# Modulated transformer layer with rotary causal attention and top-eight expert-bias mixing

A Trainium2 kernel in raw Bass, and a series of changes to it. Each change is traced through the code, then its result is given.

The attention part runs over eight KV groups of sixteen steps each: the first seven groups in an `nc.Fori` loop, the last unrolled so that feed-forward stages for the earlier of the sixteen row tiles overlap it, with a closing loop that finishes the rest. PE does the matmuls and transposes into eight named PSUM banks; operands are split into a rounded high part (ACT) and a remainder (Pool or DVE), and three matmul passes combine them. DVE does masking, row maxima, top-eight selection and the out-projection sums, ACT the exponentials and copies, Pool SBUF-only arithmetic, and SP most of the loads and the output stores. Cross-engine order is written by hand with semaphores, mostly through the helpers `Mark` (per step, unit or weight chunk), `Count` (running value) and `Tiles` (one increment per row tile, shared by whichever engine handles the tile).

## The inputs

The reference program's inputs, by name, type and shape:

~~~text
L0_attn_hidden_states: float32 [4, 512, 512]
L0_attn_Wq: float32 [4096, 512]
L0_attn_Wkr: float32 [512, 512]
L0_attn_Wdk: float32 [512, 512]
L0_attn_Wupk: float32 [512, 512]
L0_attn_Wupv: float32 [1024, 512]
L0_attn_Wo: float32 [512, 4096]
L0_ffn_router_weight: float32 [64, 512]
L0_ffn_router_bias: float32 [64]
L0_ffn_expert_bias: float32 [64, 512]
L0_c: float32 [4, 512]
L0_wmod: float32 [512, 3072]
~~~

## The kernel

This version passes the check below. Parts that the changes do not touch are left out, as marked.

~~~python
from contextlib import ExitStack
import numpy as np
import concourse.bass as bass
from concourse import mybir
F32 = mybir.dt.float32
F32R = mybir.dt.float32r
ALU = mybir.AluOpType
ACT = mybir.ActivationFunctionType
P = 128
BATCH, SEQ, HID = 4, 512, 512
HEADS, KV, HD = 32, 8, 128
GROUP = HEADS // KV
LOW = 64
ROPE_HALF = 32
EXPERTS = 64
CH = HID // P
QT = SEQ // P
TILES = BATCH * QT
STEPS = BATCH * GROUP
NOPE = HD - 2 * ROPE_HALF
KVC = NOPE + HD
CAUSAL = P * QT * (QT + 1) // 2
SCALE = 1.0 / float(np.sqrt(np.float32(HD)))
EPS = 1e-5
MASKED = -1e30
LOWEST = -3e38
CHUNKS = ["wo0", "wo1", "wo2", "wo3", "wk", "wq0", "wv", "wq1", "wq2", "wq3"]
CHUNK_STEP = {1: [0, 1], 2: [2], 3: [3], 10: [4, 5], 11: [6], 12: [7], 13: [8], 14: [9]}
HALVES = [(3, 2), (1, 0)]
FIRST_CHUNKS = CHUNKS[4:]
def q_offset(qt):
    return P * qt * (qt + 1) // 2
KEY_ORDER = [0, 1, 3, 2]
KEY_OFFSET = {0: 0, 1: 512, 3: 896, 2: 1024}
class Mark:
    def __init__(self, ctx, nc, name, per=1, stride=STEPS, start=0):
        self.sem, self.per, self.stride, self.start = ctx.enter_context(nc.semaphore(name)), per, stride, start
    def up(self, instruction):
        instruction.then_inc(self.sem, 1)
    def wait(self, engine, t, n=None):
        g, k = t
        n = self.per if n is None else n
        constant = self.start + self.per * k + n
        if isinstance(g, int):
            value = self.per * self.stride * g + constant
            if value > 0:
                engine.wait_ge(self.sem, value)
        else:
            assert constant > 0
            engine.wait_ge(self.sem, g * (self.per * self.stride) + constant)
class Count:
    def __init__(self, ctx, nc, name):
        self.sem, self.value = ctx.enter_context(nc.semaphore(name)), 0
    def up(self, instruction, by=1):
        instruction.then_inc(self.sem, by)
        self.value += by
        return self.value
    def wait(self, engine, value=None):
        engine.wait_ge(self.sem, self.value if value is None else value)
def build(nc, A, out):
    pe, act, dve, pool, sp = nc.tensor, nc.scalar, nc.vector, nc.gpsimd, nc.sync
    ctx = ExitStack()
    with ctx:
        def mark(name, per=1, stride=STEPS, start=0):
            return Mark(ctx, nc, name, per, stride, start)
        def count(name):
            return Count(ctx, nc, name)
        F_RING, W_RING = 5, 4
        base = (nc.sbuf_base + 63) // 64 * 64
        class Region:
            def __init__(self, start):
                self.at = start
            def take(self, name, shape, dt=F32):
                t = nc.alloc_sbuf_tensor_at(name, shape, dt, offset=self.at)
                self.at += (4 * int(np.prod(shape[1:])) + 31) // 32 * 32
                return t
# ... lines 77 to 93 left out
        OT = [whole.take(f"OT_{p}", [P, GROUP, SEQ], F32R) for p in ("hi", "lo")]
        PT = [whole.take(f"PT_{p}", [P, CAUSAL], F32R) for p in ("hi", "lo")]
# ... lines 96 to 157 left out
        bank = {n: ctx.enter_context(nc.psum_tensor(f"bank_{n}", [P, 512], F32))
                for n in ("ta", "tb", "s3", "s2", "s1", "q", "pv", "x")}
        wc_d = nc.dram_tensor("wc_scratch", [KV, P, CH, KVC], F32).ap()
        mod_d = nc.dram_tensor("mod_scratch", [4, BATCH, HID], F32).ap()
# ... lines 162 to 175 left out
        def load_wmod(j):
            d_wmod[j].up(sp.dma_start(wmod[j][:], wmod_v[j]), 16)
        def load_wup(n):
            if n >= 2:
                pe_comb.wait(sp, CH * (n - 1))
            d_wup[n % 2].up(sp.dma_start(wup[n % 2][:], A["wup"][n]), 16)
        def load_x(b):
            d_x[b].up(sp.dma_start(y[:, QT * b:QT * b + QT, :], x_tiles[b]), 16)
# ... lines 184 to 234 left out
        def store_modulation(j):
            act.wait_ge(dve_mod.sem, mod_done[j])
            d_mod[j % 2].up(act.dma_start(mod_d[j - 2], modrow[:, j % 2, :]), 16)
        mod_read, mod_done, gate_read = [], [], []
        def transpose_modulation():
            dve_mod.wait(pe)
            d_ident.wait(pe)
            for j in range(2):
                for c in range(CH):
                    o = (j * CH + c) * BATCH
                    mm = pe.transpose(bank["q"][:, o:o + BATCH], modrow[:, j, c * P:(c + 1) * P],
                                      ident[0:BATCH, 0:BATCH])
            pe_modT.up(mm)
            pe_modT.wait(dve)
            modT_ready.append(dve_pro.up(dve.tensor_copy(modT[:].rearrange("p j c b -> p (j c b)"),
                                                         bank["q"][:, 0:2 * CH * BATCH])))
        modT_ready = []
        def layer_norm(b):
# ... lines 253 to 262 left out
            s = slice(QT * b, QT * b + QT)
            n = pool_ln.up(pool.tensor_scalar(ve[:, s], mean_var[:, s, 1], EPS, None, ALU.add))
            pool_ln.wait(pool, n)
            n = pool_ln.up(pool.tensor_tensor(rstd[:, s], ve[:, s], power[:, s], ALU.pow))
            pool_ln.wait(dve, n)
            for j in range(QT):
                i = QT * b + j
                m = dve.tensor_scalar(y[:, i, :], y[:, i, :], mean_var[:, i, 0:1], rstd[:, i:i + 1],
                                      ALU.subtract, ALU.mult)
            dve_xn.up(m)
        def transpose_h(n):
            b, c = n // CH, n % CH
            ps = bank["s1" if n % 2 == 0 else "pv"]
            dve_xn.wait(pe, b + 1)
            if n >= 2:
# ... lines 278 to 286 left out
            dve_h.up(dve.tensor_scalar(h_raw[n % 2][:], ps[:], modT[:, 1, c, b:b + 1], modT[:, 0, c, b:b + 1],
                                       ALU.mult, ALU.add))
            dve_h.wait(act, n + 1)
            if c == 0 and b >= 2:
# ... lines 291 to 320 left out
        COMBINED = KV // 2 * CH
        COMBINE_BANKS = ["s3", "s2"] * (COMBINED // 2 - 1) + ["ta", "tb"]
        act_w = mark("act_w", 1, len(CHUNKS))
        pool_w = mark("pool_w", 1, len(CHUNKS))
        d_w = [ctx.enter_context(nc.semaphore(f"d_w{i}")) for i in range(2)]
        parts = [2 if c == "wk" else 1 for c in CHUNKS]
        FIRST = len(FIRST_CHUNKS)
        def chunk_event(i):
            return FIRST + i
        def dma_value(g, i):
            per = sum(parts[j] for j in range(i % 2, len(CHUNKS), 2))
            before = sum(parts[4 + j] for j in range(i % 2, FIRST, 2))
            local = sum(parts[j] for j in range(i % 2, i + 1, 2))
            return g * (16 * per) + 16 * (before + local)
        def first_dma_value(i):
            return 16 * sum(parts[4 + j] for j in range(i % 2, i + 1, 2))
        def chunk_load(g, name, slot, free):
            free()
            to = stage[slot]
            if name.startswith("wo"):
                src = A["wo"][bass.ts(g * GROUP + int(name[2]), P), :]
                sp.dma_start(to[:], src).then_inc(d_w[slot], 16)
            elif name.startswith("wq"):
                src = A["wq"][bass.ts(g * GROUP + int(name[2]), P), :]
                sp.dma_start(to[:], src).then_inc(d_w[slot], 16)
            elif name == "wv":
                src = wc_rows[bass.ts(g, P), :].rearrange("p (c k) -> p c k", c=CH)[:, :, NOPE:KVC]
                sp.dma_start(to[:].rearrange("p (c k) -> p c k", c=CH), src).then_inc(d_w[slot], 16)
            else:
                cols = to[:].rearrange("p (a k) -> p a k", k=2 * ROPE_HALF)
                rope = A["wkr"][bass.ts(g, P), :].rearrange("p (a k) -> p a k", k=ROPE_HALF)
                sp.dma_start(cols[:, :, 0:ROPE_HALF], rope).then_inc(d_w[slot], 16)
                nope = wc_rows[bass.ts(g, P), :].rearrange("p (c k) -> p c k", c=CH)[:, :, 0:NOPE]
                for_c = to[:].rearrange("p (c a k) -> p c a k", c=CH, a=2)[:, :, :, ROPE_HALF:2 * ROPE_HALF]
                sp.dma_start(for_c, nope.rearrange("p c (a k) -> p c a k", a=2)).then_inc(d_w[slot], 16)
        wc_rows = wc_d.rearrange("g p c k -> (g p) (c k)")
        def chunk_target(name):
            n = int(name[2]) if name[-1].isdigit() else 0
            flat = {"wo": lambda w: wo[w][:, n, :],
                    "wq": lambda w: wq[w][:, n].rearrange("p c d -> p (c d)"),
                    "wk": lambda w: wk[w][:].rearrange("p c d -> p (c d)"),
                    "wv": lambda w: wv[w][:].rearrange("p c d -> p (c d)")}[name[:2]]
            return flat(0), flat(1)
        def chunk_split(name, slot, landed, event, free):
            hi, lo = chunk_target(name)
            act.wait_ge(d_w[slot], landed)
            free()
            act_w.up(act.activation(hi, stage[slot][:], ACT.Copy))
            act_w.wait(pool, event)
            pool_w.up(pool.tensor_tensor(lo, stage[slot][:], hi.bitcast(F32), ALU.subtract))
# ... lines 371 to 400 left out
        def passes(hi_lo_a, hi_lo_b):
            return [(hi_lo_a[0], hi_lo_b[1]), (hi_lo_a[1], hi_lo_b[0]), (hi_lo_a[0], hi_lo_b[0])]
        def unit_of(t):
            return t[0], t[1] // GROUP
        def before(t, n=1):
            return t[0], t[1] - n
        def q_proj(t):
# ... lines 408 to 410 left out
            if b == 0:
                i = CHUNKS.index(f"wq{h}")
                shift = 0 if k < STEPS else 1
                pool_w.wait(pe, (g, len(CHUNKS) * (shift - 1) + chunk_event(i)), 1)
            for c in range(CH):
# ... lines 416 to 419 left out
        def q_rope(t):
            pe_qp.wait(dve, t)
            pool_q.wait(dve, before(t))
            dve.tensor_tensor(rot_c[:], bank["q"][:], cos_t[:], ALU.mult)
            dve.tensor_tensor(rot_s[0:64, :], bank["q"][64:128, :], sin_t[64:128, :], ALU.mult)
            dve_r.up(dve.tensor_tensor(rot_s[64:128, :], bank["q"][0:64, :], sin_t[0:64, :], ALU.mult))
            dve_r.wait(pool, t)
            pool_a.up(pool.tensor_tensor(rot_c[:], rot_c[:], rot_s[:], ALU.add))
        def q_split(t):
            hi, lo = qT[t[1] % 2]
            pool_a.wait(act, t)
            pe_s.wait(act, before(t, 2))
            act_q.up(act.activation(hi[:], rot_c[:], ACT.Copy))
            act_q.wait(pool, t)
            pool_q.up(pool.tensor_tensor(lo[:], rot_c[:], hi[:].bitcast(F32), ALU.subtract))
        def project(u, weights, chunk):
            g, b = u
            if b % BATCH == 0:
                shift = 0 if b < BATCH else 1
                pool_w.wait(pe, (g, len(CHUNKS) * (shift - 1) + chunk_event(CHUNKS.index(chunk))), 1)
            for c in range(CH):
                for n, (w, x) in enumerate(passes(weights, hT)):
                    mm = pe.matmul(bank["x"][:], w[:, c, :], x[:, (b % BATCH) * CH + c, :],
                                   start=(c == 0 and n == 0), stop=(c == CH - 1 and n == 2))
            return mm
        def k_proj(u):
            dve_y.wait(pe, before(u, 2))
            pe_k.up(project(u, wk, "wk"))
        def v_proj(u):
            act_kn.wait(pe, u)
            pe_v.up(project(u, wv, "wv"))
        def v_raw(u):
            pe_v.wait(act, u)
            act_k.wait(act, u)
            pool_k.wait(act, u)
            act_vraw.up(act.activation(kv_raw[:], bank["x"][:], ACT.Copy))
        def k_rope(u):
            ps = bank["x"]
            pe_k.wait(dve, u)
            dve.tensor_tensor(kv_raw[:], ps[:], cos_t[:], ALU.mult)
            dve.tensor_tensor(kv_rot[0:32, :], ps[64:96, :], sin_t[64:96, :], ALU.mult)
            dve_kr.up(dve.tensor_tensor(kv_rot[64:96, :], ps[0:32, :], sin_t[0:32, :], ALU.mult))
            dve_kr.wait(pool, u)
            pool_ka.up(pool.tensor_tensor(kv_raw[:], kv_raw[:], kv_rot[:], ALU.add))
        def k_nope(u):
            pool_ka.wait(act, u)
            act.activation(kv_raw[32:64, :], bank["x"][32:64, :], ACT.Copy)
            act_kn.up(act.activation(kv_raw[96:128, :], bank["x"][96:128, :], ACT.Copy))
        def k_split(u):
            act_kn.wait(act, u)
            pe_s.wait(act, (u[0], GROUP * u[1] - 1))
            act_k.up(act.activation(kT[0][:], kv_raw[:], ACT.Copy))
            act_k.wait(pool, u)
            pool_k.up(pool.tensor_tensor(kT[1][:], kv_raw[:], kT[0][:].bitcast(F32), ALU.subtract))
        def v_transpose(u):
            act_vraw.wait(pe, u)
            for j in range(QT):
                mm = pe.transpose(bank["x"][:, j * P:(j + 1) * P], kv_raw[:, j * P:(j + 1) * P], ident[:])
            pe_vt.up(mm)
        v_flat = [w[:].rearrange("p j d -> p (j d)") for w in v]
        def v_split_hi(u):
            pe_vt.wait(act, u)
            pe_pv.wait(act, (u[0], GROUP * u[1] - 1))
            act_v.up(act.activation(v_flat[0], bank["x"][:], ACT.Copy))
        def v_split_lo(u):
            act_v.wait(dve, u)
            dve_v.up(dve.tensor_tensor(v_flat[1], bank["x"][:], v_flat[0].bitcast(F32), ALU.subtract))
        score_bank = {3: bank["s3"][:, 0:512], 2: bank["s2"][:, 0:384], 1: bank["s1"][:, 0:256],
                      0: bank["s1"][:, 256:384]}
        QUERY_ORDER = [3, 2, 1, 0]
        def scores(t, middle=lambda: None):
            pool_q.wait(pe, t)
            if t[1] % GROUP == 0:
                pool_k.wait(pe, unit_of(t))
            dve_s.wait(pe, before(t))
            for qt in QUERY_ORDER:
                for n, (q, k) in enumerate(passes(qT[t[1] % 2], kT)):
                    mm = pe.matmul(score_bank[qt], q[:, qt * P:(qt + 1) * P], k[:, 0:(qt + 1) * P],
                                   start=(n == 0), stop=(n == 2))
                pe_s.up(mm)
                if qt == 2:
                    middle()
        def row(t, qt):
            return probs[t[1] % 2][:, q_offset(qt):q_offset(qt + 1)]
        def mask_and_max(t, half):
            m = t[1] % 2
            for qt in HALVES[half]:
                if qt:
                    pe_s.wait(dve, t, 4 if qt == 1 else 4 - qt)
                    dve.memset(wait_slot[:, qt:qt + 1], 0.0)
                ins = dve.tensor_tensor_reduce(row(t, qt), score_bank[qt], mask[:, SEQ - (qt + 1) * P:], 1.0, LOWEST,
                                               ALU.add, ALU.max, row_max[m][:, qt:qt + 1])
            dve_s.up(ins)
            dve_s.wait(dve, t, half + 1)
            cols = slice(HALVES[half][1], HALVES[half][0] + 1)
            dve_nm.up(dve.tensor_scalar(neg_max[m][:, cols], row_max[m][:, cols], -SCALE, None, ALU.mult))
        def exponentials(t, half):
            m = t[1] % 2
            dve_nm.wait(act, t, half + 1)
            for qt in HALVES[half]:
                ins = act.activation(row(t, qt), row(t, qt), ACT.Exp, bias=neg_max[m][:, qt:qt + 1], scale=SCALE,
                                     accum_out=row_sum[m][:, qt:qt + 1])
            act_exp.up(ins)
        def invert_sums(t, half):
            m = t[1] % 2
            cols = slice(HALVES[half][1], HALVES[half][0] + 1)
            act_exp.wait(dve, t, half + 1)
            dve_ri.up(dve.reciprocal(row_inv[m][:, cols], row_sum[m][:, cols]))
        def normalise(t, half):
            dve_ri.wait(act, t, half + 1)
            for qt in HALVES[half]:
                ins = act.activation(row(t, qt), row(t, qt), ACT.Copy, scale=row_inv[t[1] % 2][:, qt:qt + 1])
            if half:
                act_norm.up(ins)
        T_PARTS = [("ta", [0]), ("tb", [1, 3]), ("ta", [2])]
# ... lines 535 to 547 left out
        def part_range(n):
            keys = T_PARTS[n][1]
            start = KEY_OFFSET[keys[0]]
            return start, sum((QT - kb) * P for kb in keys)
        def split_part(t, n):
            at, size = part_range(n)
            pe_t.wait(act, t, n + 1)
            act_t.up(act.activation(PT[0][:, at:at + size], bank[T_PARTS[n][0]][:, 0:size], ACT.Copy))
            act_t.wait(dve, t, n + 1)
            dve_t.up(dve.tensor_tensor(PT[1][:, at:at + size], bank[T_PARTS[n][0]][:, 0:size],
                                       PT[0][:, at:at + size].bitcast(F32), ALU.subtract))
        def values(t, first_unit=False):
            h = t[1] % GROUP
            dve_t.wait(pe, t)
            if h == 0:
                dve_v.wait(pe, unit_of(t))
                dve_y.wait(pe, before(unit_of(t)), 3)
            else:
                dve_o.wait(pe, before(t))
            for kb in KEY_ORDER:
                for n, (a, p) in enumerate(passes(v, PT)):
                    mm = pe.matmul(bank["pv"][:, kb * P:SEQ], a[:, kb, :],
                                   p[:, KEY_OFFSET[kb]:KEY_OFFSET[kb] + (QT - kb) * P],
                                   start=(kb == 0 and n == 0), stop=(kb == KEY_ORDER[-1] and n == 2))
            pe_pv.up(mm)
        def o_split_hi(t):
            pe_pv.wait(act, t)
            act_o.up(act.activation(OT[0][:, t[1] % GROUP, :], bank["pv"][:], ACT.Copy))
        def o_split_lo(t):
            h = t[1] % GROUP
            act_o.wait(dve, t)
            dve_o.up(dve.tensor_tensor(OT[1][:, h, :], bank["pv"][:], OT[0][:, h, :].bitcast(F32), ALU.subtract))
        def out_proj(u, last=False, tiles=range(QT)):
            dve_o.wait(pe, (u[0], GROUP * u[1] + GROUP - 1))
            if u[1] == 0:
                pool_w.wait(pe, (u[0], chunk_event(3)), 1)
            for j in tiles:
                ps = bank["pv" if j % 2 == 0 else "x"]
                if j == 1 and not last:
                    dve_v.wait(pe, (u[0], u[1] + 1))
                if j >= 2:
                    dve_y.wait(pe, u, j - 1)
                if last:
                    pe.matmul(ps[:], ident[:], y[:, TILES - QT + j, :], start=True, stop=False)
                for h in range(GROUP):
                    for n, (o, w) in enumerate(passes(OT, wo)):
                        mm = pe.matmul(ps[:], o[:, h, j * P:(j + 1) * P], w[:, h, :],
                                       start=(h == 0 and n == 0 and not last), stop=(h == GROUP - 1 and n == 2))
                pe_op.up(mm)
        def add_out(u, tiles=range(QT)):
            for j in tiles:
                ps = bank["pv" if j % 2 == 0 else "x"]
                i = (u[1] % BATCH) * QT + j
                pe_op.wait(dve, u, j + 1)
                dve_y.up(dve.tensor_tensor(y[:, i, :], ps[:], y[:, i, :], ALU.add))
        def gate_out(j):
            ps = bank["pv" if j % 2 == 0 else "x"]
            pe_op.wait(dve, last_unit, j + 1)
            if j == 0:
                d_rows[BATCH - 1].wait(dve, 64)
            dve_y.up(dve.tensor_tensor(y[:, TILES - QT + j, :], ps[:], gate1[BATCH - 1][:], ALU.mult))
        final, last_unit = (KV - 1, STEPS - 1), (KV - 1, BATCH - 1)
        class Tiles:
            def __init__(self, name):
                self.sem = ctx.enter_context(nc.semaphore(name))
            def up(self, instruction):
                instruction.then_inc(self.sem, 1)
            def wait(self, engine, i):
                if i >= 0:
                    engine.wait_ge(self.sem, min(i, TILES - 1) + 1)
        (gated, x1, stat, aggregated, with_eps, root, normed, scaled, shifted, transposed, h2T_copy, logits_done,
         bias, minus_max, exp_done, top_done, replaced, chosen, weighed, wT, wT_copy, mix_done, mixed, gated2,
         out_done) = (Tiles(f"f_{n}") for n in (
             "gated", "x1", "stat", "aggregated", "with_eps", "root", "normed", "scaled", "shifted", "transposed",
             "h2T", "logits", "bias", "minus_max", "exp", "top", "replaced", "chosen", "weighed", "wT", "wT_copy",
             "mix", "mixed", "gated2", "out"))
        d_xin, d_router = count("d_xin"), count("d_router")
        d_rows = [count(f"d_rows{b}") for b in range(BATCH)]
        d_out = [count(f"d_out{i}") for i in range(F_RING)]
        x_rows = A["x"].rearrange("(i p) n -> i p n", p=P)
        out_rows = out.rearrange("(i p) n -> i p n", p=P)
        def real(stage):
            def run(i, *args):
                if 0 <= i < TILES:
                    stage(i, *args)
            return run
        @real
        def ffn_load(i):
            b = i // QT
            if i == 0:
                pool_w.wait(sp, (KV - 1, chunk_event(3)), 1)
                pe_qp.wait(sp, (KV - 1, GROUP - 1))
                d_router.up(sp.dma_start(experts[:], A["eb"]), 16)
                d_router.up(sp.dma_start(router[:], A["rw"]), 16)
                d_router.up(sp.dma_start(router_bias[:], A["rb"].broadcast_to([P, EXPERTS])), 16)
            x1.wait(sp, i - 1)
            d_xin.up(sp.dma_start(x_in[:], x_rows[i]), 16)
            if i % QT == 0:
                load_rows(b + 1)
        def load_rows(b):
            if b < BATCH:
                pe_qp.wait(sp, (KV - 1, GROUP * b + GROUP - 1))
                for n, tiles in enumerate((gate1, shift2, scale2, gate2)):
                    d_rows[b].up(sp.dma_start(tiles[b][:], mod_d[n, b:b + 1, :].broadcast_to([P, HID])), 16)
        @real
        def ffn_gate(i):
            b, j = i // QT, i % QT
            if b == BATCH - 1:
                return
            d_rows[b].wait(pool, 64)
            dve_y.wait(pool, (KV - 1, b), j + 1)
            gated.up(pool.tensor_tensor(y[:, i, :], y[:, i, :], gate1[b][:], ALU.mult))
        @real
        def ffn_x1(i):
            if i < TILES - QT:
                gated.wait(dve, i)
            else:
                dve_y.wait(dve, last_unit, i - (TILES - QT) + 1)
            d_xin.wait(dve, 16 * (i + 1))
            x1.up(dve.tensor_tensor(y[:, i, :], y[:, i, :], x_in[:], ALU.add))
        @real
        def ffn_stats(i):
            m = i % F_RING
            x1.wait(dve, i)
            mixed.wait(dve, i - F_RING)
            stat.up(dve.bn_stats(bn6[m][:], y[:, i, :]))
            stat.wait(dve, i)
            aggregated.up(dve.bn_aggr(small[m][:, 0:2], bn6[m][:]))
            aggregated.wait(pool, i)
            with_eps.up(pool.tensor_scalar(small[m][:, 2:3], small[m][:, 1:2], EPS, None, ALU.add))
            with_eps.wait(pool, i)
            root.up(pool.tensor_tensor(small[m][:, 3:4], small[m][:, 2:3], minus_half[:], ALU.pow))
        @real
        def ffn_norm(i, with_pool=True):
            b, m = i // QT, i % F_RING
            if i % QT == 0:
                d_rows[b].wait(dve, 64)
            if i in (0, F_RING - 1):
                pe_qp.wait(dve, (KV - 1, (2 if i == 0 else 3) * GROUP - 1))
            if i >= F_RING:
                d_out[m].wait(dve, 16 * (i // F_RING))
            mean, rstd_i = small[m][:, 0:1], small[m][:, 3:4]
            if with_pool:
                root.wait(dve, i)
                normed.up(dve.tensor_scalar(h2[m][:], y[:, i, :], mean, rstd_i, ALU.subtract, ALU.mult))
                normed.wait(pool, i)
                scaled.up(pool.tensor_tensor(h2[m][:], h2[m][:], scale2[b][:], ALU.mult))
                scaled.wait(pool, i)
                shifted.up(pool.tensor_tensor(h2[m][:], h2[m][:], shift2[b][:], ALU.add))
            else:
                aggregated.wait(dve, i)
                scaled.up(dve.scalar_tensor_tensor(out=h2[m][:], in0=y[:, i, :], scalar=mean, in1=scale2[b][:],
                                                   op0=ALU.subtract, op1=ALU.mult))
                root.wait(dve, i)
                scaled.wait(dve, i)
                shifted.up(dve.scalar_tensor_tensor(out=h2[m][:], in0=h2[m][:], scalar=rstd_i, in1=shift2[b][:],
                                                    op0=ALU.mult, op1=ALU.add))
        @real
        def ffn_transpose(i, ps):
            shifted.wait(pe, i)
            for c in range(CH):
                mm = pe.transpose(bank[ps][:, c * P:(c + 1) * P], h2[i % F_RING][:, c * P:(c + 1) * P], ident[:])
            transposed.up(mm)
        @real
        def ffn_h2T(i, ps):
            transposed.wait(act, i)
            logits_done.wait(act, i - 1)
            h2T_copy.up(act.activation(h2T[:], bank[ps][:], ACT.Copy))
        @real
        def ffn_logits(i, ps):
            h2T_copy.wait(pe, i)
            d_router.wait(pe, 48)
            for c in range(CH):
                mm = pe.matmul(bank[ps][:, 0:EXPERTS], h2T[:, c * P:(c + 1) * P], router[:, c, :],
                               start=(c == 0), stop=(c == CH - 1))
            logits_done.up(mm)
        @real
        def ffn_bias(i, ps):
            s, w = small[i % F_RING], i % W_RING
            logits_done.wait(dve, i)
            chosen.wait(dve, i - W_RING)
            d_router.wait(dve, 48)
            bias.up(dve.tensor_tensor_reduce(logit[w][:], bank[ps][:, 0:EXPERTS], router_bias[:], 1.0, LOWEST,
                                             ALU.add, ALU.max, s[:, 4:5]))
            bias.wait(dve, i)
            minus_max.up(dve.tensor_scalar(s[:, 5:6], s[:, 4:5], -1.0, None, ALU.mult))
        @real
        def ffn_exp(i):
            s, w = small[i % F_RING], i % W_RING
            minus_max.wait(act, i)
            exp_done.up(act.activation(logit[w][:], logit[w][:], ACT.Exp, bias=s[:, 5:6], accum_out=s[:, 6:7]))
        @real
        def ffn_top(i):
            s, w, t8 = small[i % F_RING], i % W_RING, top8[i % F_RING]
            exp_done.wait(dve, i)
            weighed.wait(dve, i - W_RING)
            dve.reciprocal(s[:, 7:8], s[:, 6:7])
            top_done.up(dve.max(t8[:], logit[w][:]))
            top_done.wait(dve, i)
            replaced.up(dve.match_replace(rest[w][:], t8[:], logit[w][:], 0.0))
            replaced.wait(dve, i)
            chosen.up(dve.tensor_tensor(rest[w][:], logit[w][:], rest[w][:], ALU.subtract))
            chosen.wait(dve, i)
            wT.wait(dve, i - W_RING)
            weighed.up(dve.tensor_scalar(weight[w][:], rest[w][:], s[:, 7:8], 0.0, ALU.mult, ALU.add,
                                         accum_out=s[:, 8:9]))
        @real
        def ffn_weights_T(i, ps):
            weighed.wait(pe, i)
            wT.up(pe.transpose(bank[ps][0:EXPERTS, 0:P], weight[i % W_RING][:], ident[:]))
        @real
        def ffn_weights_copy(i, ps):
            wT.wait(act, i)
            mix_done.wait(act, i - W_RING)
            wT_copy.up(act.activation(weightT[i % W_RING][:], bank[ps][0:EXPERTS, 0:P], ACT.Copy))
        @real
        def ffn_mix(i, ps):
            wT_copy.wait(pe, i)
            mix_done.up(pe.matmul(bank[ps][:], weightT[i % W_RING][:], experts[:], start=True, stop=True))
        @real
        def ffn_out(i, ps):
            b, m = i // QT, i % F_RING
            mix_done.wait(dve, i)
            shifted.wait(dve, i)
            mixed.up(dve.scalar_tensor_tensor(out=h2[m][:], in0=h2[m][:], scalar=small[m][:, 8:9],
                                              in1=bank[ps][:], op0=ALU.mult, op1=ALU.add))
            mixed.wait(pool, i)
            gated2.up(pool.tensor_tensor(h2[m][:], h2[m][:], gate2[b][:], ALU.mult))
            gated2.wait(pool, i)
            out_done.up(pool.tensor_tensor(h2[m][:], h2[m][:], y[:, i, :], ALU.add))
            out_done.wait(sp, i)
            d_out[m].up(sp.dma_start(out_rows[i], h2[m][:]), 16)
        def step(g, k, last=False, first=False):
            t, u = (g, k), (g, k // GROUP)
            h = k % GROUP
            has1, has3 = not last or k + 1 < STEPS, not last or k + 3 < STEPS
            more = not last or u[1] + 1 < BATCH
            nxt1, nxt3, prev, un = (g, k + 1), (g, k + 3), (g, k - 1), (g, u[1] + 1)
            nxt2 = (g, k + 2)
            has2 = not last or k + 2 < STEPS
            n = k - GROUP - 1 if last and k > GROUP else None
            transpose_part(t, 0)
            transpose_part(t, 1)
            if has1:
                if n is not None:
                    bias.wait(pe, n - 3)
                    wT_copy.wait(pe, n - 4)
                    mixed.wait(pe, n - 5)
                scores(nxt1, middle=lambda: transpose_part(t, 2))
            else:
                transpose_part(t, 2)
            if has3:
                if n is not None:
                    h2T_copy.wait(pe, n - 2)
                q_proj(nxt3)
            if h == 0 and not first:
                out_proj(before(u))
            if more and h == 1:
                k_proj(un)
            if more and h == 2:
                v_proj(un)
            if more and h == 3:
                v_transpose(un)
            if n is not None:
                dve_s.wait(pe, nxt1 if has1 else t)
                ffn_logits(n - 2, "s2")
                ffn_weights_T(n - 3, "s1")
                ffn_mix(n - 4, "s3")
            values(t)
            if n is not None:
                dve_r.wait(pe, nxt3 if has3 else final)
                h2T_copy.wait(pe, n - 2)
                ffn_transpose(n - 1, "q")
            split_part(t, 0)
            split_part(t, 1)
            if n is not None:
                ffn_exp(n - 3)
                ffn_h2T(n - 2, "q")
            if not first:
                o_split_hi(prev)
# ... lines 828 to 845 left out
            if more and h == 2:
                k_split(un)
            if n is not None:
                ffn_top(n - 3)
                ffn_norm(n - 1)
            if has1:
                exponentials(nxt1, 1)
                for half in (0, 1):
                    invert_sums(nxt1, half)
                    normalise(nxt1, half)
            split_chunks(g, k, last)
            if has3:
                q_rope(nxt3)
            if more and h == 1:
                k_rope(un)
            if h == 0 and not first:
                add_out(before(u))
            if n is not None:
                ffn_bias(n - 2, "s2")
                ffn_weights_copy(n - 3, "s1")
                ffn_out(n - 4, "s3")
            if n is not None:
                ffn_x1(n)
                ffn_stats(n)
            if last and k >= GROUP:
                ffn_gate(k - GROUP)
                ffn_load(k - GROUP)
        def split_chunks(g, k, last):
            for i in CHUNK_STEP.get(k, []):
                name = CHUNKS[i]
                if last and i >= 4:
                    continue
                def free(name=name):
                    if name[:2] == "wo":
                        pe_pv.wait(act, (g, 0))
                    elif name == "wv":
                        pe_v.wait(act, (g, BATCH - 1))
                    elif name == "wk":
                        pe_k.wait(act, (g, BATCH - 1))
                    else:
                        pe_qp.wait(act, (g, STEPS - GROUP + int(name[2])))
                chunk_split(name, i % 2, dma_value(g, i), (g, chunk_event(i)), free)
        def group_loads(g, last=False):
            for i, name in enumerate(CHUNKS):
                if last and i >= 4:
                    break
                def stage_free(i=i):
                    pool_w.wait(sp, (g, chunk_event(i) - 2), 1)
                chunk_load(g if i < 4 else g + 1, name, i % 2, stage_free)
        zero = (0, 0)
        rot_clear = dve_pro.up(dve.memset(kv_rot[:], 0.0))
        half_ready = dve_pro.up(dve.memset(minus_half[:], -0.5))
        def split_first(i):
            chunk_split(FIRST_CHUNKS[i], i % 2, first_dma_value(i), (0, i), lambda: None)
        def load_first(i):
            def stage_free():
                if i >= 2:
                    pool_w.wait(sp, (0, i - 2), 1)
                if FIRST_CHUNKS[i] in ("wk", "wv"):
                    for w in d_wc:
                        w.wait(sp, 16)
            chunk_load(0, FIRST_CHUNKS[i], i % 2, stage_free)
        def key_start():
            pool_h.wait(pe, CH)
            k_proj(zero)
            dve_pro.wait(dve, rot_clear)
            d_const.wait(dve, 48)
            k_rope(zero)
        def key_end():
            k_nope(zero)
            k_split(zero)
        def query(n):
            if n == 0:
                dve_pro.wait(pe, modT_ready[0])
            q_proj((0, n))
            q_rope((0, n))
        def query_end(n):
            if n == 1:
                dve_mod.wait(act, mod_done[5])
            q_split((0, n))
        def first_scores():
            dve_h.wait(pe, BATCH * CH - 1)
            act_comb.wait(pe, COMBINED - 2)
            scores(zero)
            for w in d_mod:
                w.wait(dve, 32)
            for half in (0, 1):
                mask_and_max(zero, half)
                exponentials(zero, half)
            for half in (0, 1):
                invert_sums(zero, half)
                normalise(zero, half)
        def combine_late(i):
            for j in (4, 5):
                dve_mod.wait(pe, mod_read[j])
            combine(i)
        C, M, H, W = combine, modulation, transpose_h, split_first
# ... lines 943 to 956 left out
        for dst, name in ((cos_t, "cos"), (sin_t, "sin"), (mask, "mask")):
            d_const.up(sp.dma_start(dst[:], A[name]), 16)
        load_x(2)
        load_wmod(3)
        load_first(2)
        load_wup(2)
        load_x(3)
        load_first(3)
        load_wmod(4)
        load_wmod(5)
        load_wup(3)
        load_first(4)
        load_first(5)
        pool_h.wait(pe)
        act_comb.wait(pe)
        dve_h.wait(pe)
        act_h.wait(dve)
        pool_h.wait(dve)
        pe_mod.wait(act)
        for w in d_wc:
            w.wait(act)
            w.wait(sp)
        dve_pro.wait(pool, half_ready)
        dve_y.wait(dve, (0, -1))
        step(0, 0, first=True)
        with nc.Fori(0, KV - 1) as g:
            group_loads(g)
            for k in range(1, STEPS + 1):
                step(g, k)
        group_loads(KV - 1, last=True)
        load_rows(0)
        for k in range(1, STEPS):
            step(KV - 1, k, last=True)
        o_split_hi(final)
        o_split_lo(final)
        for n in range(TILES - GROUP - 1, TILES + 4):
            j = n - (TILES - GROUP - 1)
            if j < QT:
                out_proj(last_unit, tiles=[j], last=True)
                gate_out(j)
            ffn_exp(n - 3)
            ffn_h2T(n - 2, "q")
            ffn_top(n - 3)
            ffn_norm(n - 1, False)
            bias.wait(pe, n - 3)
            ffn_logits(n - 2, "s2")
            wT_copy.wait(pe, n - 4)
            ffn_weights_T(n - 3, "s1")
            mixed.wait(pe, n - 5)
            ffn_mix(n - 4, "s3")
            h2T_copy.wait(pe, n - 2)
            ffn_transpose(n - 1, "q")
            ffn_bias(n - 2, "s2")
            ffn_weights_copy(n - 3, "s1")
            ffn_out(n - 4, "s3")
            ffn_x1(n)
            ffn_stats(n)
            ffn_gate(n + 1)
            ffn_load(n + 1)
        for w in d_out:
            w.wait(sp)
def kernel(L0_attn_hidden_states, L0_attn_Wq, L0_attn_Wkr, L0_attn_Wdk, L0_attn_Wupk, L0_attn_Wupv, L0_attn_Wo,
           L0_ffn_router_weight, L0_ffn_router_bias, L0_ffn_expert_bias, L0_c, L0_wmod):
    import concourse.bacc as bacc
    from concourse.bass_utils import run_bass_kernel_spmd
    def lay(a, shape=None):
        a = np.ascontiguousarray(a)
        return a if shape is None else a.reshape(shape)
    upk = np.asarray(L0_attn_Wupk).reshape(KV, NOPE, HID)
    upv = np.asarray(L0_attn_Wupv).reshape(KV, HD, HID)
    up = np.concatenate([upk, upv], axis=1).reshape(KV // 2, 2 * KVC, CH, P).transpose(0, 3, 2, 1)
    inv_freq = 1.0 / 10000.0 ** (np.arange(0, HD, 2, dtype=np.float32) / HD)
    freqs = np.outer(np.arange(SEQ, dtype=np.float32), inv_freq)
    emb = np.concatenate([freqs, freqs], axis=-1)
    sign = np.concatenate([np.ones(HD // 2, np.float32), -np.ones(HD // 2, np.float32)])[:, None]
    causal = np.zeros((P, SEQ), np.float32)
    causal[:, SEQ - P:] = np.where(np.tril(np.ones((P, P), bool)), 0.0, MASKED)
    arrays = {
        "x": lay(L0_attn_hidden_states, (BATCH * SEQ, HID)),
        "c": lay(np.asarray(L0_c).T.reshape(CH, P, BATCH).transpose(1, 0, 2)),
        "wmod": lay(L0_wmod),
        "wq": lay(np.asarray(L0_attn_Wq).reshape(HEADS, HD, CH, P).transpose(0, 3, 2, 1), (HEADS * P, HID)),
        "wkr": lay(np.asarray(L0_attn_Wkr).reshape(KV, 2 * ROPE_HALF, CH, P).transpose(0, 3, 2, 1),
                   (KV * P, CH * 2 * ROPE_HALF)),
        "wdk": lay(L0_attn_Wdk),
        "wup": lay(up),
        "wo": lay(np.asarray(L0_attn_Wo).T),
        "rw": lay(np.asarray(L0_ffn_router_weight).T.reshape(CH, P, EXPERTS).transpose(1, 0, 2)),
        "rb": lay(L0_ffn_router_bias, (1, EXPERTS)),
        "eb": lay(L0_ffn_expert_bias),
        "cos": lay(np.cos(emb).astype(np.float32).T),
        "sin": lay(np.sin(emb).astype(np.float32).T * sign),
        "mask": causal,
        "ident": np.eye(P, dtype=np.float32),
    }
    nc = bacc.Bacc("TRN2", target_bir_lowering=False, num_devices=1)
    aps = {n: nc.dram_tensor(f"in_{n}", a.shape, F32, kind="ExternalInput").ap() for n, a in arrays.items()}
    out = nc.dram_tensor("out_y", (BATCH * SEQ, HID), F32, kind="ExternalOutput").ap()
    build(nc, aps, out)
    r = run_bass_kernel_spmd(nc, [{f"in_{n}": a for n, a in arrays.items()}], core_ids=[0])
    return r.results[0]["out_y"].reshape(BATCH, SEQ, HID)
~~~

## The check

Each version is built for the chip and then run in the instruction-level simulator with its race detector on. The run must end, and the outputs must be finite and agree with the reference within bounds. A version can fail by a data race (a PSUM bank conflict among them), a semaphore race, a deadlock, NaN or inf, wrong values, a read of memory that it has not written, or a refusal by the build. The simulator fills memory that was never written with NaN and refuses most reads of bytes that still belong to an earlier tile.

## Change 1, to the kernel above

~~~diff
--- before.py
+++ after.py
@@ -621,6 +621,7 @@
              "gated", "x1", "stat", "aggregated", "with_eps", "root", "normed", "scaled", "shifted", "transposed",
              "h2T", "logits", "bias", "minus_max", "exp", "top", "replaced", "chosen", "weighed", "wT", "wT_copy",
              "mix", "mixed", "gated2", "out"))
+        dve_end = count("dve_end")
         d_xin, d_router = count("d_xin"), count("d_router")
         d_rows = [count(f"d_rows{b}") for b in range(BATCH)]
         d_out = [count(f"d_out{i}") for i in range(F_RING)]
@@ -696,6 +697,7 @@
                 shifted.up(pool.tensor_tensor(h2[m][:], h2[m][:], shift2[b][:], ALU.add))
             else:
                 aggregated.wait(dve, i)
+                shifted.wait(dve, i - 1)
                 scaled.up(dve.scalar_tensor_tensor(out=h2[m][:], in0=y[:, i, :], scalar=mean, in1=scale2[b][:],
                                                    op0=ALU.subtract, op1=ALU.mult))
                 root.wait(dve, i)
@@ -765,7 +767,7 @@
             wT_copy.wait(pe, i)
             mix_done.up(pe.matmul(bank[ps][:], weightT[i % W_RING][:], experts[:], start=True, stop=True))
         @real
-        def ffn_out(i, ps):
+        def ffn_out(i, ps, by=pool):
             b, m = i // QT, i % F_RING
             mix_done.wait(dve, i)
             shifted.wait(dve, i)
@@ -989,14 +991,13 @@
             step(KV - 1, k, last=True)
         o_split_hi(final)
         o_split_lo(final)
-        for n in range(TILES - GROUP - 1, TILES + 4):
+        for n in range(TILES - GROUP - 1, TILES):
             j = n - (TILES - GROUP - 1)
-            if j < QT:
-                out_proj(last_unit, tiles=[j], last=True)
-                gate_out(j)
             ffn_exp(n - 3)
             ffn_h2T(n - 2, "q")
             ffn_top(n - 3)
+            if j:
+                gate_out(j - 1)
             ffn_norm(n - 1, False)
             bias.wait(pe, n - 3)
             ffn_logits(n - 2, "s2")
@@ -1006,6 +1007,8 @@
             ffn_mix(n - 4, "s3")
             h2T_copy.wait(pe, n - 2)
             ffn_transpose(n - 1, "q")
+            if j < QT:
+                out_proj(last_unit, tiles=[j], last=True)
             ffn_bias(n - 2, "s2")
             ffn_weights_copy(n - 3, "s1")
             ffn_out(n - 4, "s3")
@@ -1013,6 +1016,38 @@
             ffn_stats(n)
             ffn_gate(n + 1)
             ffn_load(n + 1)
+        a, b, c, d = range(TILES - QT, TILES)
+        ffn_norm(d, False)
+        ffn_h2T(c, "q")
+        ffn_exp(b)
+        mixed.wait(pe, a - 1)
+        ffn_mix(a, "s3")
+        bias.wait(pe, b)
+        ffn_logits(c, "s2")
+        ffn_transpose(d, "ta")
+        ffn_top(b)
+        ffn_h2T(d, "ta")
+        ffn_bias(c, "s2")
+        wT_copy.wait(pe, a)
+        ffn_weights_T(b, "s1")
+        ffn_logits(d, "tb")
+        ffn_exp(c)
+        ffn_weights_copy(b, "s1")
+        ffn_out(a, "s3")
+        ffn_bias(d, "tb")
+        ffn_mix(b, "pv")
+        ffn_top(c)
+        ffn_exp(d)
+        ffn_weights_T(c, "x")
+        ffn_weights_copy(c, "x")
+        ffn_out(b, "pv", dve)
+        ffn_mix(c, "q")
+        ffn_top(d)
+        ffn_weights_T(d, "s2")
+        ffn_weights_copy(d, "s2")
+        ffn_out(c, "q", dve)
+        ffn_mix(d, "ta")
+        ffn_out(d, "ta", dve)
         for w in d_out:
             w.wait(sp)
 def kernel(L0_attn_hidden_states, L0_attn_Wq, L0_attn_Wkr, L0_attn_Wdk, L0_attn_Wupk, L0_attn_Wupv, L0_attn_Wo,
~~~

The change delays `gate_out` and `out_proj` within the closing loop, ends that loop at `TILES`, writes the last tiles' stages out by hand over more banks, and adds a `shifted` wait, the counter `dve_end` and a `by` argument. Two things are to be checked: whether Pool's increments of `scaled` and `shifted` precede DVE's, and whether each reused bank's last read precedes the PE write that overwrites it.

`step` runs `ffn_norm(n - 1)` on Pool for n = 1 to 10, so the first ten increments of `scaled` and `shifted` are Pool's, for tiles 0 to 9. DVE's branch starts at tile 10, where `shifted.wait(dve, i - 1)` asks for 9 + 1 = 10 before DVE's first `scaled.up`. Pool's tenth `shifted` follows its `scaled.wait(pool, i)`, so Pool's counts and that wait all come first.

In the loop, `dve_y.wait(pe, u, j - 1)` puts `gate_out(j - 2)` before `out_proj` refills its bank. Afterwards `mixed.wait(pe, a - 1)`, `bias.wait(pe, b)` and `wT_copy.wait(pe, a)` clear `s3`, `s2` and `s1`. `values` waited on `dve_t`, past the splits of `ta` and `tb`. `ffn_x1` of tile 15 waits for all four `gate_out` counts, and the `shifted` that `ffn_transpose(d, "ta")` needs comes later on DVE, so `pv` and `x` are read. `h2T_copy` waits of tiles 14 and 15 precede the mixes into `q` and `ta`; `weighed` of tile 15 follows `ffn_bias(c, "s2")`.

Verdict: it passes the check.

Result: the version passed the check.

## Change 2, on top of change 1

~~~diff
--- before.py
+++ after.py
@@ -773,11 +773,18 @@
             shifted.wait(dve, i)
             mixed.up(dve.scalar_tensor_tensor(out=h2[m][:], in0=h2[m][:], scalar=small[m][:, 8:9],
                                               in1=bank[ps][:], op0=ALU.mult, op1=ALU.add))
-            mixed.wait(pool, i)
-            gated2.up(pool.tensor_tensor(h2[m][:], h2[m][:], gate2[b][:], ALU.mult))
-            gated2.wait(pool, i)
-            out_done.up(pool.tensor_tensor(h2[m][:], h2[m][:], y[:, i, :], ALU.add))
-            out_done.wait(sp, i)
+            if by is pool:
+                mixed.wait(pool, i)
+                gated2.up(pool.tensor_tensor(h2[m][:], h2[m][:], gate2[b][:], ALU.mult))
+                gated2.wait(pool, i)
+                out_done.up(pool.tensor_tensor(h2[m][:], h2[m][:], y[:, i, :], ALU.add))
+                out_done.wait(sp, i)
+            else:
+                mixed.wait(dve, i)
+                dve_end.up(dve.tensor_tensor(h2[m][:], h2[m][:], gate2[b][:], ALU.mult))
+                dve_end.wait(dve)
+                dve_end.up(dve.tensor_tensor(h2[m][:], h2[m][:], y[:, i, :], ALU.add))
+                dve_end.wait(sp)
             d_out[m].up(sp.dma_start(out_rows[i], h2[m][:]), 16)
         def step(g, k, last=False, first=False):
             t, u = (g, k), (g, k // GROUP)
~~~

The change makes `ffn_out` branch on `by`: the Pool path is kept, and otherwise DVE multiplies by `gate2`, adds `y` and counts both instructions on `dve_end` before the store. Two things are to be checked: whether each `dve_end` wait names the count reached by the instruction it must follow, and whether `gate2[b]`, `y` and the mixed `h2[m]` are all complete for DVE when it reads them.

Only `ffn_out(b, "pv", dve)`, `ffn_out(c, "q", dve)` and `ffn_out(d, "ta", dve)` take the new branch, with two increments of `dve_end` each: 1 and 2, 3 and 4, 5 and 6. `Count.wait` uses the value reached at that line, so `dve_end.wait(dve)` asks for 1, 3 and 5 between multiply and add, and `dve_end.wait(sp)` asks for 2, 4 and 6 after the add. DVE makes every increment, in the order of its one queue, and each add waits for its multiply, so no threshold is met by another instruction.

The tiles are 13, 14 and 15, where `b` inside `ffn_out` is 3. At tile 12, `ffn_norm` made DVE pass `d_rows[b].wait(dve, 64)`: four row DMAs of 16, `gate2` among them, all landed. `y[:, i, :]` is last written by `ffn_x1`, and `x1.wait(dve, i)` in `ffn_stats` covers it. `mixed.wait(dve, i)` covers `h2[m]`. Pool's last tile is 12, in another `h2` slot, so each store follows finished data.

Verdict: it passes the check.

Result: the version passed the check.

## Change 3, to the kernel above

This one passes the check and is taken as given; a later change starts from it.

~~~diff
--- before.py
+++ after.py
@@ -621,6 +621,7 @@
              "gated", "x1", "stat", "aggregated", "with_eps", "root", "normed", "scaled", "shifted", "transposed",
              "h2T", "logits", "bias", "minus_max", "exp", "top", "replaced", "chosen", "weighed", "wT", "wT_copy",
              "mix", "mixed", "gated2", "out"))
+        dve_end = count("dve_end")
         d_xin, d_router = count("d_xin"), count("d_router")
         d_rows = [count(f"d_rows{b}") for b in range(BATCH)]
         d_out = [count(f"d_out{i}") for i in range(F_RING)]
~~~

## Change 4, on top of change 3

~~~diff
--- before.py
+++ after.py
@@ -697,6 +697,7 @@
                 shifted.up(pool.tensor_tensor(h2[m][:], h2[m][:], shift2[b][:], ALU.add))
             else:
                 aggregated.wait(dve, i)
+                shifted.wait(dve, i - 1)
                 scaled.up(dve.scalar_tensor_tensor(out=h2[m][:], in0=y[:, i, :], scalar=mean, in1=scale2[b][:],
                                                    op0=ALU.subtract, op1=ALU.mult))
                 root.wait(dve, i)
~~~

The change makes DVE wait for the previous tile's `shifted` before the first instruction of the branch of `ffn_norm` that does not use Pool. Two things are to be checked: whether the increments that `shifted.wait(dve, i - 1)` needs can always arrive without later DVE work, and whether its threshold is right where the increments of `shifted` pass from Pool to DVE.

The branch first runs for tile 10, at n = 11. On the way there DVE passes `gate_out(j)` with j = 0, whose `pe_op.wait(dve, last_unit, j + 1)` needs `out_proj(last_unit, tiles=[j], last=True)`. PE issues that after the last step's `ffn_transpose(n - 1, "q")` on tile 9, which begins with `shifted.wait(pe, i)` for count 10. The Trainium skill's TensorE page has matmuls complete in program order, so the ten increments already stand when DVE arrives. For tiles 11 to 15 the wait names DVE's own `shifted.up` from the trip before, earlier on the same queue. No later DVE work is needed.

`Tiles.wait` asks for `min(i, TILES - 1) + 1`. `step` calls `ffn_norm(n - 1)` with Pool for tiles 0 to 9, ten increments; DVE's first is the eleventh. At i = 10 the threshold is 9 + 1 = 10, Pool's last. At i = 11 to 15 it is 11 to 15, each supplied by tile i - 1, and DVE's increment for tile i comes after the wait.

Verdict: it passes the check.

Result: the version passed the check.

## Change 5, to the kernel above

~~~diff
--- before.py
+++ after.py
@@ -989,11 +989,8 @@
             step(KV - 1, k, last=True)
         o_split_hi(final)
         o_split_lo(final)
-        for n in range(TILES - GROUP - 1, TILES + 4):
+        for n in range(TILES - GROUP - 1, TILES):
             j = n - (TILES - GROUP - 1)
-            if j < QT:
-                out_proj(last_unit, tiles=[j], last=True)
-                gate_out(j)
             ffn_exp(n - 3)
             ffn_h2T(n - 2, "q")
             ffn_top(n - 3)
@@ -1006,6 +1003,8 @@
             ffn_mix(n - 4, "s3")
             h2T_copy.wait(pe, n - 2)
             ffn_transpose(n - 1, "q")
+            if j < QT:
+                out_proj(last_unit, tiles=[j], last=True)
             ffn_bias(n - 2, "s2")
             ffn_weights_copy(n - 3, "s1")
             ffn_out(n - 4, "s3")
~~~

The change ends the closing loop at `TILES`, removes the `gate_out` call, and moves `out_proj` to after `ffn_transpose`. Two things are to be checked: whether `dve_y` still reaches the counts that `out_proj` and `ffn_x1` wait for on `last_unit`, and whether every stage through the store in `ffn_out` is still issued for each of the last tiles.

`add_out(before(u))` in `step` goes no further than unit (7, 2), and the removed `gate_out` raised `dve_y` for `last_unit`. `ffn_x1` of tile 12 waits for that count at n = 12, `out_proj` with j = 2 at n = 13; neither is served. The loop ends at n = 15, so `ffn_out(n - 4)` stops at tile 11. Both are faults, but a third is met sooner, at n = 11.

Pool makes the first ten increments of `scaled`, tiles 0 to 9, and for tile 9 waits `scaled.wait(pool, i)` for 10. DVE makes the eleventh at tile 10. Between `normed.up` of tile 9 and that increment, DVE waits on Pool's `gated` of tile 10, issued one step earlier, and older tiles, the load of tile 10, the store of tile 5, and PE work issued before `ffn_transpose` of tile 9, some of it through ACT. `root.wait(dve, i)` stands after the increment. `gate_out(0)` had tied DVE to `out_proj`, behind that transpose's `shifted.wait(pe, i)`. Now DVE's increment can satisfy Pool's wait instead of Pool's own product: a semaphore race.

Verdict: it fails with a semaphore race.

Result: the version failed with a semaphore race.

~~~text
SemaphoreRace: DVE (I-7073) increments semaphore 177:f_scaled from 10 to 11 and is not ordered after Pool (I-7015)'s wait for it >= 10, which can be met by Pool (I-7013) (incremented it to 10) and also by this update: on hardware the wait may pass after either.
~~~

## Change 6, on top of change 1

~~~diff
--- before.py
+++ after.py
@@ -621,7 +621,6 @@
              "gated", "x1", "stat", "aggregated", "with_eps", "root", "normed", "scaled", "shifted", "transposed",
              "h2T", "logits", "bias", "minus_max", "exp", "top", "replaced", "chosen", "weighed", "wT", "wT_copy",
              "mix", "mixed", "gated2", "out"))
-        dve_end = count("dve_end")
         d_xin, d_router = count("d_xin"), count("d_router")
         d_rows = [count(f"d_rows{b}") for b in range(BATCH)]
         d_out = [count(f"d_out{i}") for i in range(F_RING)]
@@ -991,13 +990,14 @@
             step(KV - 1, k, last=True)
         o_split_hi(final)
         o_split_lo(final)
-        for n in range(TILES - GROUP - 1, TILES):
+        for n in range(TILES - GROUP - 1, TILES + 4):
             j = n - (TILES - GROUP - 1)
+            if j < QT:
+                out_proj(last_unit, tiles=[j], last=True)
+                gate_out(j)
             ffn_exp(n - 3)
             ffn_h2T(n - 2, "q")
             ffn_top(n - 3)
-            if j:
-                gate_out(j - 1)
             ffn_norm(n - 1, False)
             bias.wait(pe, n - 3)
             ffn_logits(n - 2, "s2")
~~~

The change removes `dve_end`, sets the closing loop's bound to `TILES + 4`, and replaces the deferred `gate_out` with `out_proj` and `gate_out(j)` at the top of the body; the rest stays. Two things are to be checked: whether each last tile goes through `out_proj` once, keeping `pe_op` in step with `gate_out`, and whether the loop and the written-out stages together issue each stage once per tile.

`out_proj(last_unit, tiles=[j], last=True)` now stands twice in the body, at the top and after `ffn_transpose(n - 1, "q")`, both under `if j < QT:`. Each call raises `pe_op` once. At n = 11 the top call for tile j = 0 gives `last_unit` its count 1, which `gate_out(0)` takes, and the lower call, again j = 0 into `pv`, gives count 2.

At n = 12 the top call for j = 1 issues 13 matmuls into `x`: one with `ident`, then four heads of three passes. Only the last gives count 3. `gate_out(1)` asks `pe_op.wait(dve, last_unit, j + 1)` for count 2, already supplied by the repeated j = 0. DVE then reads `x` with no order against those 13 writes; the Trainium skill's PSUM page states that the hardware does not arbitrate such a collision.

At the second place, n = 16 to 19 carry tiles 12 to 15 through `ffn_out`, and the written-out stages issue them again. That fault begins after n = 12, so the collision on `x` is met first.

Verdict: it fails with a data race.

Result: the version failed with a data race.

~~~text
PsumBankConflict: PSUM bank conflict (core 0): DVE READ(bank_x) and the earlier PE WRITE(bank_x) both use PSUM bank 7, partitions 0-31, and nothing orders them: the earlier instruction is PE instruction #8572 and engine DVE is only synchronized with PE instructions through #8559. Two engines may not access one 2048-byte PSUM bank within the same 32-partition quadrant at the same time, reads included and whether or not their bytes overlap (here partitions 0-127 on PE and 0-127 on DVE): the bank is one single-ported RAM per partition and the hardware does not arbitrate. On trn2 the NEFF runs to completion and NRT reports TRAINIUM_NC_ERROR_TYPE_PSUM_COLLISION (NRT_EXEC_COMPLETED_WITH_ERR, code 1004), a colliding read can return corrupted data and a colliding Activation or DVE write is mostly dropped; measured for every pairing of a PE write, an Activation read or write and a DVE read or write in one block, clean across quadrants and across banks. Order the two with a semaphore wait, or put them on different banks. (neuron-cc's scheduler fences such pairs, in a pass concourse does not run; Tile serializes the accesses to each PSUM bank.)
[cut]
~~~
